# A change to a kernel

A Trainium2 kernel in Tile for eight cores. Each change is traced through the code before it is run; then its result is given, and at the end why.

## The inputs

From the reference program:

~~~python
kernel_name = 'mk_adaln_ffn_d1_seqx_r8_947eaa'
~~~

The reference program's inputs, by name, type and shape, before any split over the cores:

~~~text
x: bfloat16 [128, 32, 512]
cond_128: bfloat16 [128, 128]
L0_cond_W0: bfloat16 [128, 128]
L0_cond_b0: bfloat16 [128]
L0_cond_W1: bfloat16 [128, 128]
L0_cond_b1: bfloat16 [128]
L0_cond_W2: bfloat16 [128, 8]
L0_cond_b2: bfloat16 [8]
L0_cond_weight: bfloat16 [8, 32, 32, 1]
L0_cond_bias_k: bfloat16 [8, 32]
L0_ffn_W_base: bfloat16 [512, 512]
L0_ffn_b_base: bfloat16 [512]
L0_ffn_A_w: bfloat16 [16, 512]
L0_ffn_B_w: bfloat16 [512, 16]
L0_ffn_router_w: bfloat16 [8, 512]
L0_ffn_cores: bfloat16 [8, 16, 16]
~~~

## The kernel

This version passes the check below.

~~~python
import concourse.bass as bass
from concourse import mybir
from concourse.libnrt import PhysicalAddress, get_dma_mask_from_physical, logical_to_physical_core_id
BF = mybir.dt.bfloat16
F32 = mybir.dt.float32
ALU = mybir.AluOpType
ACTF = mybir.ActivationFunctionType
AX = mybir.AxisListType
PSUM = bass.MemoryType.PSUM
def input_shard_spec():
    return {
        "x": (("core_a", "core_b", "hbm"), None, None),
        "cond_128": (("core_a", "core_b", "hbm"), None),
    }
def _phys_of_rank(arm, rank):
    return logical_to_physical_core_id(arm.logical - arm.logical % 8 + rank, arm.node_id_4)
def _incoming(arm):
    return sum(get_dma_mask_from_physical(_phys_of_rank(arm, r), arm.pa.phys).bit_count() for r in range(1, 8))
def bc(ap, axis, n):
    ap = ap.unsqueeze(axis)
    shape = list(ap.shape)
    shape[axis] = n
    return ap.to_broadcast(shape)
def kernel(tc, ins, outs):
    nc = tc.nc
    V, S, G, T = nc.vector, nc.scalar, nc.gpsimd, nc.tensor
    out = outs[0]
    xv = ins["x"][:, :, :].rearrange("b c h -> (b c) h").rearrange("(t p) h -> p t h", p=128)
    Wv = ins["L0_ffn_W_base"][:, :].rearrange("(c p) d -> p c d", p=128)
    ov = out[:, :, :].rearrange("b c h -> (b c) h").rearrange("(r t p) h -> p r t h", p=128, t=4)
    with (
        tc.sbuf_pool(name="sb", bufs=1) as sb,
        tc.tile_pool(name="pt", bufs=2, space=PSUM) as pt,
        tc.tile_pool(name="pz", bufs=3, space=PSUM) as pz,
        tc.tile_pool(name="ps", bufs=3, space=PSUM) as ps,
    ):
        def tile(name, shape, dt=BF):
            return sb.tile(shape, dt, name=name)
        every = [tile(f"every{t}", [128, 8, 512]) for t in range(4)]
        mine = [tile(f"mine{t}", [128, 512]) for t in range(4)]
        emb = tile("emb", [16, 128])
        W0, W1 = tile("W0", [128, 128]), tile("W1", [128, 128])
        W2, b2r = tile("W2", [128, 8]), tile("b2r", [128, 8])
        b0, b1 = tile("b0", [128, 1]), tile("b1", [128, 1])
        wn, wbd = tile("wn", [128, 2, 32]), tile("wbd", [128, 2, 4, 32])
        bkp, Bk = tile("bkp", [128, 2]), tile("Bk", [128, 2, 128])
        xs = [tile(f"xs{t}", [128, 512]) for t in range(4)]
        ws = [tile(f"ws{j}", [128, 512]) for j in range(4)]
        ext_n = tile("ext_n", [128, 512])
        cor, Bw = tile("cor", [128, 16]), tile("Bw", [128, 4, 16])
        bbr = tile("bbr", [128, 512])
        ident, ones = tile("ident", [128, 128]), tile("ones", [128, 128])
        mask, fold = tile("mask", [128, 4, 32]), tile("fold", [128, 32])
        erep, rdiag = tile("erep", [128, 2, 4, 32]), tile("rdiag", [128, 16])
        warm = tile("warm", [128, 1], F32)
        h1 = tile("h1", [128, 128])
        WT = tile("WT", [128, 4, 4, 128])
        def dummies(n):
            p = pz.tile([128, 128], F32, name="p_dummy", tag="z")
            for _ in range(n):
                T.matmul(p[:], lhsT=ones[:], rhs=ones[:], start=True, stop=True)
        with tc.manual_schedule():
            nc.sync.dma_start(out=emb[:], in_=ins["cond_128"][:, :])
            nc.sync.dma_start(out=W0[:], in_=ins["L0_cond_W0"][:, :])
            nc.sync.dma_start(out=b0[:], in_=ins["L0_cond_b0"][:].unsqueeze(1))
            nc.sync.dma_start(out=W1[:], in_=ins["L0_cond_W1"][:, :])
            nc.sync.dma_start(out=b1[:], in_=ins["L0_cond_b1"][:].unsqueeze(1))
            V.memset(ident[:], 0.0)
            G.affine_select(out=ident[:], in_=ident[:], compare_op=ALU.not_equal, fill=1.0, base=0,
                            pattern=[[-1, 128]], channel_multiplier=1)
            G.dma_start(out=W2[:], in_=ins["L0_cond_W2"][:, :])
            G.dma_start(out=b2r[:], in_=ins["L0_cond_b2"][:].partition_broadcast(128))
            G.dma_start(out=wn[:], in_=ins["L0_cond_weight"][:, :, :, :].rearrange(
                "k o i u -> (k o) (i u)").rearrange("(c p) i -> p c i", p=128))
            G.dma_start(out=bkp[:], in_=ins["L0_cond_bias_k"][:, :].rearrange(
                "k o -> (k o)").rearrange("(c p) -> p c", p=128))
            G.dma_start(out=cor[:], in_=ins["L0_ffn_cores"][:, :, :].rearrange("e r q -> (e r) q"))
            G.dma_start(out=Bw[:], in_=ins["L0_ffn_B_w"][:, :].rearrange("(c p) r -> p c r", p=128))
            V.memset(ones[:], 1.0)
            V.memset(ext_n[:], 0.0)
            nc.sync.dma_start(out=ext_n[0:8, :], in_=ins["L0_ffn_router_w"][:, :])
            nc.sync.dma_start(out=ext_n[8:24, :], in_=ins["L0_ffn_A_w"][:, :])
            nc.sync.dma_start(out=ws[0][:], in_=Wv[:, 0, :])
            nc.sync.dma_start(out=ws[1][:], in_=Wv[:, 1, :])
            nc.sync.dma_start(out=xs[0][:], in_=xv[:, 0, :])
            nc.sync.dma_start(out=ws[2][:], in_=Wv[:, 2, :])
            nc.sync.dma_start(out=ws[3][:], in_=Wv[:, 3, :])
            nc.sync.dma_start(out=xs[1][:], in_=xv[:, 1, :])
            nc.sync.dma_start(out=bbr[:], in_=ins["L0_ffn_b_base"][:].partition_broadcast(128))
            nc.sync.dma_start(out=xs[2][:], in_=xv[:, 2, :])
            nc.sync.dma_start(out=xs[3][:], in_=xv[:, 3, :])
            S.activation(warm[:], ones[:, 0:1], ACTF.Gelu)
            V.memset(h1[:], 0.0)
            V.memset(erep[:], 0.0)
            V.memset(rdiag[:], 0.0)
            V.memset(mask[:], 0.0)
            for b in range(4):
                V.memset(mask[32 * b : 32 * b + 32, b, :], 1.0)
            with nc.allow_low_precision("sum of a 0/1 row"):
                V.tensor_reduce(fold[:], ident[:].rearrange("p (b i) -> p i b", b=4), axis=AX.X, op=ALU.add)
            dummies(14)
            p = ps.tile([128, 16], BF, name="p_emb", tag="s")
            T.transpose(p[:], emb[:], ident[0:16, 0:16])
            embT = tile("embT", [128, 16])
            V.tensor_copy(embT[:], p[:])
            dummies(2)
            p = ps.tile([128, 16], F32, name="p_h0", tag="s")
            T.matmul(p[:], lhsT=W0[:], rhs=embT[:], start=True, stop=True)
            h0 = tile("h0", [128, 16])
            S.activation(h0[:], p[:], ACTF.Gelu, bias=b0[:])
            dummies(7)
            p = ps.tile([128, 16], F32, name="p_h1", tag="s")
            T.matmul(p[:], lhsT=W1[:], rhs=h0[:], start=True, stop=True)
            S.activation(h1[:, 0:16], p[:], ACTF.Gelu, bias=b1[:])
            dummies(5)
            pl = ps.tile([128, 8], F32, name="p_l", tag="s")
            T.matmul(pl[:], lhsT=h1[:], rhs=W2[:], start=True, stop=False)
            T.matmul(pl[:], lhsT=ident[:], rhs=b2r[:], start=False, stop=True)
            nmax, ssum, rs = tile("nmax", [16, 1], F32), tile("ssum", [16, 1], F32), tile("rs", [16, 1], F32)
            e = tile("e", [16, 8], F32)
            V.tensor_reduce(nmax[:], pl[0:16, :], axis=AX.X, op=ALU.max, negate=True)
            S.activation(e[:], pl[0:16, :], ACTF.Exp, bias=nmax[:], accum_out=ssum[:])
            S.activation(erep[0:16].rearrange("p c k i -> p (c k) i"), bc(pl[0:16, :], 2, 32), ACTF.Exp, bias=nmax[:])
            pex = pt.tile([128, 4, 24], BF, name="p_ext", tag="t")
            for c in range(4):
                T.transpose(pex[:, c, :], ext_n[:, 128 * c : 128 * c + 128], ident[:, 0:24])
            ext = tile("ext", [128, 4, 136])
            V.tensor_copy(ext[:, :, 0:128].rearrange("p c (e r) -> p c e r", e=8), bc(pex[:, :, 8:24], 2, 8))
            V.tensor_copy(ext[:, :, 128:136], pex[:, :, 0:8])
            V.tensor_tensor(wbd[:], bc(wn[:], 2, 4), bc(mask[:], 1, 2), op=ALU.mult)
            dummies(4)
            def w_transpose(j, copy):
                p = pt.tile([128, 4, 128], BF, name=f"p_W{j}", tag="t")
                for c in range(4):
                    T.transpose(p[:, c, :], ws[j][:, 128 * c : 128 * c + 128], ident[:])
                copy(WT[:, j, :, :], p[:])
            pw = ps.tile([128, 2, 32], F32, name="p_w", tag="s")
            for c in range(2):
                T.matmul(pw[:, c, :], lhsT=wbd[:, c], rhs=fold[:], start=True, stop=True)
            wki = tile("wki", [128, 2, 32])
            V.reciprocal(rs[:], ssum[:])
            V.tensor_scalar(rdiag[0:16, :], ident[0:16, 0:16], rs[:], None, op0=ALU.mult)
            V.tensor_copy(wki[:], pw[:])
            w_transpose(0, S.copy)
            patt = ps.tile([128, 2, 16], F32, name="p_att", tag="s")
            for c in range(2):
                T.matmul(patt[:, c, :], lhsT=erep[:, c], rhs=rdiag[:], start=True, stop=True)
            w_transpose(1, S.copy)
            G.tensor_copy(Bk[:], bc(bkp[:], 2, 128))
            L = [tile(f"L{t}", [128, 2, 4, 32]) for t in range(4)]
            AT = [tile(f"AT{t}", [128, 4, 32]) for t in range(4)]
            yT = [tile(f"yT{t}", [128, 4, 128]) for t in range(4)]
            xb = [tile(f"xb{t}", [128, 512]) for t in range(4)]
            st = [dict() for _ in range(4)]
            att = tile("att", [128, 2, 16])
            def build_L(t):
                V.tensor_tensor(L[t][:], bc(patt[:, :, 4 * t : 4 * t + 4] if t == 0 else att[:, :, 4 * t : 4 * t + 4], 3, 32),
                                bc(bc(fold[:], 1, 4), 1, 2), op=ALU.mult)
            def agg(t):
                p = ps.tile([128, 32], F32, name=f"p_A{t}", tag="s")
                for c in range(2):
                    T.matmul(p[:], lhsT=L[t][:, c], rhs=wki[:, c, :], start=(c == 0), stop=(c == 1))
                V.tensor_tensor(AT[t][:], bc(p[:], 1, 4), mask[:], op=ALU.mult)
            def y_bias(t):
                st[t]["py"] = p = pz.tile([128, 4, 128], F32, name=f"p_y{t}", tag="z")
                for c in range(2):
                    T.matmul(p[:], lhsT=Bk[:, c, :], rhs=bc(L[t][:, c].rearrange("p b i -> p (b i)"), 1, 4),
                             start=(c == 0), stop=False)
            def y_main(t):
                p = st[t]["py"]
                a = AT[t][:].rearrange("p b o -> p (b o)")
                for c in range(4):
                    T.matmul(p[:, c, :], lhsT=xs[t][:, 128 * c : 128 * c + 128], rhs=a, start=False, stop=(c == 3))
                V.tensor_copy(yT[t][:, 0:2, :], p[:, 0:2, :])
                S.copy(yT[t][:, 2:4, :], p[:, 2:4, :])
            def route(t):
                s = st[t]
                s["pe"] = p = ps.tile([128, 136], F32, name=f"p_e{t}", tag="s")
                for c in range(4):
                    T.matmul(p[:], lhsT=yT[t][:, c, :], rhs=ext[:, c, :], start=(c == 0), stop=(c == 3))
                nm = tile(f"nm{t}", [128, 1], F32)
                sm = tile(f"sm{t}", [128, 1], F32)
                s["rc"], s["sm"], s["ex"] = tile(f"rc{t}", [128, 1], F32), sm, tile(f"ex{t}", [128, 8], F32)
                V.tensor_reduce(nm[:], p[:, 128:136], axis=AX.X, op=ALU.max, negate=True)
                S.activation(s["ex"][:], p[:, 128:136], ACTF.Exp, bias=nm[:], accum_out=sm[:])
            def weigh(t):
                s = st[t]
                V.reciprocal(s["rc"][:], s["sm"][:])
                s["Q"] = tile(f"Q{t}", [128, 8, 16])
                V.scalar_tensor_tensor(s["Q"][:], s["pe"][:, 0:128].rearrange("p (e r) -> p e r", e=8), s["rc"][:],
                                       bc(s["ex"][:], 2, 16), op0=ALU.mult, op1=ALU.mult)
            def base(t):
                st[t]["pm"] = pm = pz.tile([128, 512], F32, name=f"p_m{t}", tag="z")
                for c in range(4):
                    T.matmul(pm[:], lhsT=yT[t][:, c, :], rhs=WT[:, :, c, :], start=(c == 0), stop=False)
                T.matmul(pm[:, 256:512], lhsT=ident[:], rhs=xb[t][:, 256:512], start=False, stop=False)
            def finish(t):
                s = st[t]
                p = ps.tile([128, 128], BF, name=f"p_p{t}", tag="s")
                T.transpose(p[:], s["Q"][:].rearrange("p e r -> p (e r)"), ident[:])
                P = tile(f"P{t}", [128, 128])
                V.tensor_copy(P[:], p[:])
                pm = s["pm"]
                T.matmul(pm[:], lhsT=P[:], rhs=CB[:], start=False, stop=True)
                V.tensor_tensor(mine[t][:, 0:256], pm[:, 0:256], xb[t][:, 0:256], op=ALU.add)
                S.copy(mine[t][:, 256:512], pm[:, 256:512])
            build_L(0)
            agg(0)
            V.tensor_copy(att[:], patt[:])
            y_bias(0)
            w_transpose(2, S.copy)
            y_main(0)
            build_L(1)
            w_transpose(3, S.copy)
            agg(1)
            G.tensor_tensor(xb[0][:], xs[0][:], bbr[:], op=ALU.add)
            G.tensor_tensor(xb[1][:], xs[1][:], bbr[:], op=ALU.add)
            route(0)
            y_bias(1)
            CB = tile("CB", [128, 512])
            p = pt.tile([16, 128], BF, name="p_cor", tag="t")
            T.transpose(p[:], cor[:], ident[:])
            corT = tile("corT", [16, 128])
            S.copy(corT[:], p[:])
            p = pt.tile([16, 4, 128], BF, name="p_Bw", tag="t")
            for c in range(4):
                T.transpose(p[:, c, :], Bw[:, c, :], ident[:])
            BwT = tile("BwT", [16, 512])
            S.mul(BwT[:], p[:].rearrange("q c p -> q (c p)"), 2.0)
            y_main(1)
            weigh(0)
            base(0)
            p = pt.tile([128, 512], F32, name="p_CB", tag="t")
            T.matmul(p[:], lhsT=corT[:], rhs=BwT[:], start=True, stop=True)
            S.copy(CB[:], p[:])
            finish(0)
            build_L(2)
            build_L(3)
            agg(2)
            agg(3)
            for t in range(1, 4):
                route(t)
                if t < 3:
                    V.tensor_tensor(xb[t + 1][:], xs[t + 1][:], bbr[:], op=ALU.add)
                    y_bias(t + 1)
                    y_main(t + 1)
                weigh(t)
                base(t)
                finish(t)
        with tc.collective(replica_groups=[list(range(8))], shared_outs=[v[:] for v in every], sems=4) as cc:
            for arm in tc.SwitchCoreId([mybir.EngineType.Pool, mybir.EngineType.SP], n=512):
                rank = arm.logical % 8
                if rank == 0:
                    cc.wait_entry_barrier(synchronizes=[v[:] for v in every])
                    for t in range(4):
                        nc.sync.dma_start(out=ov[:, 0, t, :], in_=mine[t][:])
                        cc.wait_inc(cc.sems[t], _incoming(arm), acquire=[every[t][:]])
                        nc.sync.dma_start(out=ov[:, 1:8, t, :], in_=every[t][:, 1:8, :])
                else:
                    phys = _phys_of_rank(arm, 0)
                    dst = PhysicalAddress.from_phys(phys)
                    mask0 = get_dma_mask_from_physical(arm.pa.phys, phys)
                    for t in range(4):
                        cc.remote_dma(every[t][:, rank, :], mine[t][:], remote_sem=cc.sems[t],
                                      pid=dst.pnc, routing_id=dst.rid, dma_engine_mask=mask0)
~~~

## The check

Each version is built for the chip and then run in the instruction-level simulator with its race detector on. The run must end, and the outputs must be finite and agree with the reference within bounds. A version can fail by a data race, a semaphore race, a deadlock, NaN or inf, wrong values, a read of memory that it has not written, or a refusal by the build. The simulator fills memory that was never written with NaN and refuses most reads of bytes that still belong to an earlier tile. Tile gives a tile its slot at its first write; tiles of one tag take their slots in the order in which the code first writes them, while other ready work may be reordered; a deadlock over slots is found when the kernel is built. The race detector takes semaphore waits and drains, with what follows from them, as order. Queue order serves between TensorE's matmuls and transposes, except in the row-tile case below; on another engine it does not order a compute instruction's write after an earlier compute instruction's read, whatever the distance. It also counts as data races, when nothing orders them, two engines on one PSUM bank and 32-partition quadrant, reads included; two matmuls from different row tiles of one tiling mode into one bank and quadrant; and two Pool instructions in which different Q7 cores both read or both write the same 16 partitions, the cores being counted from each operand's start partition. A wait on an engine's compute instruction covers its earlier compute instructions. Most reads of SBUF or PSUM bytes last written under another tensor's name are refused, padding included.

## Change 1, to the kernel above

~~~diff
--- before.py
+++ after.py
@@ -30,9 +30,9 @@
     ov = out[:, :, :].rearrange("b c h -> (b c) h").rearrange("(r t p) h -> p r t h", p=128, t=4)
     with (
         tc.sbuf_pool(name="sb", bufs=1) as sb,
-        tc.tile_pool(name="pt", bufs=2, space=PSUM) as pt,
-        tc.tile_pool(name="pz", bufs=3, space=PSUM) as pz,
+        tc.tile_pool(name="pz", bufs=2, space=PSUM) as pz,
         tc.tile_pool(name="ps", bufs=3, space=PSUM) as ps,
+        tc.tile_pool(name="pt", bufs=1, space=PSUM) as pt,
     ):
         def tile(name, shape, dt=BF):
             return sb.tile(shape, dt, name=name)
@@ -55,10 +55,12 @@
         warm = tile("warm", [128, 1], F32)
         h1 = tile("h1", [128, 128])
         WT = tile("WT", [128, 4, 4, 128])
+        def pair(name, dt=F32):
+            return [pz.tile([128, 512 if dt == F32 else 1024], dt, name=f"{name}{h}", tag=f"z{h}") for h in "ab"]
         def dummies(n):
-            p = pz.tile([128, 128], F32, name="p_dummy", tag="z")
+            p = pt.tile([128, 512], F32, name="p_dummy", tag="t")[:, 0:128]
             for _ in range(n):
-                T.matmul(p[:], lhsT=ones[:], rhs=ones[:], start=True, stop=True)
+                T.matmul(p, lhsT=ones[:], rhs=ones[:], start=True, stop=True)
         with tc.manual_schedule():
             nc.sync.dma_start(out=emb[:], in_=ins["cond_128"][:, :])
             nc.sync.dma_start(out=W0[:], in_=ins["L0_cond_W0"][:, :])
@@ -115,25 +117,30 @@
             dummies(5)
             pl = ps.tile([128, 8], F32, name="p_l", tag="s")
             T.matmul(pl[:], lhsT=h1[:], rhs=W2[:], start=True, stop=False)
+            dummies(3)
             T.matmul(pl[:], lhsT=ident[:], rhs=b2r[:], start=False, stop=True)
             nmax, ssum, rs = tile("nmax", [16, 1], F32), tile("ssum", [16, 1], F32), tile("rs", [16, 1], F32)
             e = tile("e", [16, 8], F32)
             V.tensor_reduce(nmax[:], pl[0:16, :], axis=AX.X, op=ALU.max, negate=True)
             S.activation(e[:], pl[0:16, :], ACTF.Exp, bias=nmax[:], accum_out=ssum[:])
             S.activation(erep[0:16].rearrange("p c k i -> p (c k) i"), bc(pl[0:16, :], 2, 32), ACTF.Exp, bias=nmax[:])
-            pex = pt.tile([128, 4, 24], BF, name="p_ext", tag="t")
+            pex = ps.tile([128, 4, 24], BF, name="p_ext", tag="s")
             for c in range(4):
                 T.transpose(pex[:, c, :], ext_n[:, 128 * c : 128 * c + 128], ident[:, 0:24])
             ext = tile("ext", [128, 4, 136])
             V.tensor_copy(ext[:, :, 0:128].rearrange("p c (e r) -> p c e r", e=8), bc(pex[:, :, 8:24], 2, 8))
             V.tensor_copy(ext[:, :, 128:136], pex[:, :, 0:8])
             V.tensor_tensor(wbd[:], bc(wn[:], 2, 4), bc(mask[:], 1, 2), op=ALU.mult)
-            dummies(4)
+            dummies(5)
             def w_transpose(j, copy):
-                p = pt.tile([128, 4, 128], BF, name=f"p_W{j}", tag="t")
+                p = pz.tile([128, 4, 256], BF, name=f"p_W{j}", tag="zab"[0] + "ab"[j % 2])
+                p = p[:].rearrange("p a b -> p (a b)")[:, 0:512].rearrange("p (c q) -> p c q", c=4)
                 for c in range(4):
                     T.transpose(p[:, c, :], ws[j][:, 128 * c : 128 * c + 128], ident[:])
-                copy(WT[:, j, :, :], p[:])
+                if copy is not None:
+                    copy(WT[:, j, :, :], p)
+                return p
+            pW0 = w_transpose(0, None)
             pw = ps.tile([128, 2, 32], F32, name="p_w", tag="s")
             for c in range(2):
                 T.matmul(pw[:, c, :], lhsT=wbd[:, c], rhs=fold[:], start=True, stop=True)
@@ -141,11 +148,11 @@
             V.reciprocal(rs[:], ssum[:])
             V.tensor_scalar(rdiag[0:16, :], ident[0:16, 0:16], rs[:], None, op0=ALU.mult)
             V.tensor_copy(wki[:], pw[:])
-            w_transpose(0, S.copy)
+            S.copy(WT[:, 0, :, :], pW0)
+            w_transpose(1, S.copy)
             patt = ps.tile([128, 2, 16], F32, name="p_att", tag="s")
             for c in range(2):
                 T.matmul(patt[:, c, :], lhsT=erep[:, c], rhs=rdiag[:], start=True, stop=True)
-            w_transpose(1, S.copy)
             G.tensor_copy(Bk[:], bc(bkp[:], 2, 128))
             L = [tile(f"L{t}", [128, 2, 4, 32]) for t in range(4)]
             AT = [tile(f"AT{t}", [128, 4, 32]) for t in range(4)]
@@ -154,30 +161,35 @@
             st = [dict() for _ in range(4)]
             att = tile("att", [128, 2, 16])
             def build_L(t):
-                V.tensor_tensor(L[t][:], bc(patt[:, :, 4 * t : 4 * t + 4] if t == 0 else att[:, :, 4 * t : 4 * t + 4], 3, 32),
+                a = patt if t == 0 else att
+                V.tensor_tensor(L[t][:], bc(a[:, :, 4 * t : 4 * t + 4], 3, 32),
                                 bc(bc(fold[:], 1, 4), 1, 2), op=ALU.mult)
             def agg(t):
-                p = ps.tile([128, 32], F32, name=f"p_A{t}", tag="s")
+                st[t]["pA"] = p = ps.tile([128, 32], F32, name=f"p_A{t}", tag="s")
                 for c in range(2):
                     T.matmul(p[:], lhsT=L[t][:, c], rhs=wki[:, c, :], start=(c == 0), stop=(c == 1))
-                V.tensor_tensor(AT[t][:], bc(p[:], 1, 4), mask[:], op=ALU.mult)
+            def mask_A(t):
+                V.tensor_tensor(AT[t][:], bc(st[t]["pA"][:], 1, 4), mask[:], op=ALU.mult)
             def y_bias(t):
-                st[t]["py"] = p = pz.tile([128, 4, 128], F32, name=f"p_y{t}", tag="z")
-                for c in range(2):
-                    T.matmul(p[:], lhsT=Bk[:, c, :], rhs=bc(L[t][:, c].rearrange("p b i -> p (b i)"), 1, 4),
-                             start=(c == 0), stop=False)
+                st[t]["py"] = pair(f"p_y{t}")
+                for p in st[t]["py"]:
+                    for c in range(2):
+                        T.matmul(p[:, 0:256], lhsT=Bk[:, c, :], rhs=bc(L[t][:, c].rearrange("p b i -> p (b i)"), 1, 2),
+                                 start=(c == 0), stop=False)
             def y_main(t):
-                p = st[t]["py"]
                 a = AT[t][:].rearrange("p b o -> p (b o)")
                 for c in range(4):
-                    T.matmul(p[:, c, :], lhsT=xs[t][:, 128 * c : 128 * c + 128], rhs=a, start=False, stop=(c == 3))
-                V.tensor_copy(yT[t][:, 0:2, :], p[:, 0:2, :])
-                S.copy(yT[t][:, 2:4, :], p[:, 2:4, :])
+                    T.matmul(st[t]["py"][c // 2][:, 128 * (c % 2) : 128 * (c % 2) + 128],
+                             lhsT=xs[t][:, 128 * c : 128 * c + 128], rhs=a, start=False, stop=(c % 2 == 1))
+            def y_evac(t):
+                pa, pb = st[t]["py"]
+                V.tensor_copy(yT[t][:, 0:2, :], pa[:, 0:256].rearrange("p (c q) -> p c q", c=2))
+                S.copy(yT[t][:, 2:4, :], pb[:, 0:256].rearrange("p (c q) -> p c q", c=2))
             def route(t):
                 s = st[t]
                 s["pe"] = p = ps.tile([128, 136], F32, name=f"p_e{t}", tag="s")
-                for c in range(4):
-                    T.matmul(p[:], lhsT=yT[t][:, c, :], rhs=ext[:, c, :], start=(c == 0), stop=(c == 3))
+                for i, c in enumerate((2, 3, 0, 1)):
+                    T.matmul(p[:], lhsT=yT[t][:, c, :], rhs=ext[:, c, :], start=(i == 0), stop=(i == 3))
                 nm = tile(f"nm{t}", [128, 1], F32)
                 sm = tile(f"sm{t}", [128, 1], F32)
                 s["rc"], s["sm"], s["ex"] = tile(f"rc{t}", [128, 1], F32), sm, tile(f"ex{t}", [128, 8], F32)
@@ -190,62 +202,77 @@
                 V.scalar_tensor_tensor(s["Q"][:], s["pe"][:, 0:128].rearrange("p (e r) -> p e r", e=8), s["rc"][:],
                                        bc(s["ex"][:], 2, 16), op0=ALU.mult, op1=ALU.mult)
             def base(t):
-                st[t]["pm"] = pm = pz.tile([128, 512], F32, name=f"p_m{t}", tag="z")
-                for c in range(4):
-                    T.matmul(pm[:], lhsT=yT[t][:, c, :], rhs=WT[:, :, c, :], start=(c == 0), stop=False)
-                T.matmul(pm[:, 256:512], lhsT=ident[:], rhs=xb[t][:, 256:512], start=False, stop=False)
-            def finish(t):
+                st[t]["pm"] = pm = pair(f"p_m{t}")
+                for h in range(2):
+                    for c in range(4):
+                        T.matmul(pm[h][:, 0:256], lhsT=yT[t][:, c, :], rhs=WT[:, 2 * h : 2 * h + 2, c, :],
+                                 start=(c == 0), stop=False)
+                T.matmul(pm[1][:, 0:256], lhsT=ident[:], rhs=xb[t][:, 256:512], start=False, stop=False)
+            def turn(t):
                 s = st[t]
                 p = ps.tile([128, 128], BF, name=f"p_p{t}", tag="s")
                 T.transpose(p[:], s["Q"][:].rearrange("p e r -> p (e r)"), ident[:])
-                P = tile(f"P{t}", [128, 128])
-                V.tensor_copy(P[:], p[:])
+                s["P"] = tile(f"P{t}", [128, 128])
+                V.tensor_copy(s["P"][:], p[:])
+            def finish(t):
+                s = st[t]
                 pm = s["pm"]
-                T.matmul(pm[:], lhsT=P[:], rhs=CB[:], start=False, stop=True)
-                V.tensor_tensor(mine[t][:, 0:256], pm[:, 0:256], xb[t][:, 0:256], op=ALU.add)
-                S.copy(mine[t][:, 256:512], pm[:, 256:512])
+                T.matmul(pm[1][:, 0:256], lhsT=s["P"][:], rhs=CB[:, 256:512], start=False, stop=True)
+                T.matmul(pm[0][:, 0:256], lhsT=s["P"][:], rhs=CB[:, 0:256], start=False, stop=True)
+                S.copy(mine[t][:, 256:512], pm[1][:, 0:256])
+                V.tensor_tensor(mine[t][:, 0:256], pm[0][:, 0:256], xb[t][:, 0:256], op=ALU.add)
             build_L(0)
+            V.tensor_copy(att[:], patt[:])
             agg(0)
-            V.tensor_copy(att[:], patt[:])
+            mask_A(0)
+            w_transpose(2, S.copy)
             y_bias(0)
-            w_transpose(2, S.copy)
-            y_main(0)
             build_L(1)
-            w_transpose(3, S.copy)
-            agg(1)
-            G.tensor_tensor(xb[0][:], xs[0][:], bbr[:], op=ALU.add)
-            G.tensor_tensor(xb[1][:], xs[1][:], bbr[:], op=ALU.add)
-            route(0)
-            y_bias(1)
-            CB = tile("CB", [128, 512])
+            pW3 = w_transpose(3, None)
             p = pt.tile([16, 128], BF, name="p_cor", tag="t")
             T.transpose(p[:], cor[:], ident[:])
             corT = tile("corT", [16, 128])
-            S.copy(corT[:], p[:])
+            G.tensor_copy(corT[:], p[:])
+            y_main(0)
+            agg(1)
+            y_evac(0)
+            mask_A(1)
+            G.tensor_copy(WT[:, 3, :, :], pW3)
+            G.tensor_tensor(xb[0][:], xs[0][:], bbr[:], op=ALU.add)
+            G.tensor_tensor(xb[1][:], xs[1][:], bbr[:], op=ALU.add)
             p = pt.tile([16, 4, 128], BF, name="p_Bw", tag="t")
             for c in range(4):
                 T.transpose(p[:, c, :], Bw[:, c, :], ident[:])
             BwT = tile("BwT", [16, 512])
             S.mul(BwT[:], p[:].rearrange("q c p -> q (c p)"), 2.0)
+            route(0)
+            y_bias(1)
             y_main(1)
-            weigh(0)
-            base(0)
+            y_evac(1)
+            CB = tile("CB", [128, 512])
             p = pt.tile([128, 512], F32, name="p_CB", tag="t")
             T.matmul(p[:], lhsT=corT[:], rhs=BwT[:], start=True, stop=True)
             S.copy(CB[:], p[:])
+            weigh(0)
+            base(0)
+            turn(0)
             finish(0)
             build_L(2)
             build_L(3)
             agg(2)
             agg(3)
+            mask_A(2)
+            mask_A(3)
             for t in range(1, 4):
                 route(t)
                 if t < 3:
                     V.tensor_tensor(xb[t + 1][:], xs[t + 1][:], bbr[:], op=ALU.add)
                     y_bias(t + 1)
                     y_main(t + 1)
+                    y_evac(t + 1)
                 weigh(t)
                 base(t)
+                turn(t)
                 finish(t)
         with tc.collective(replica_groups=[list(range(8))], shared_outs=[v[:] for v in every], sems=4) as cc:
             for arm in tc.SwitchCoreId([mybir.EngineType.Pool, mybir.EngineType.SP], n=512):
~~~

### Trace

1. The hunks, in order.
 - Pools: `pt` goes from 2 slots to 1, `pz` from 3 to 2 and now carries tags `za` and `zb`; `ps` stays at 3.
 - `pair` makes two one-bank tiles; `dummies` moves to `pt` tag `t`.
 - `dummies(3)` goes between the two `pl` matmuls; `p_ext` moves to `ps`; `dummies(4)` becomes 5.
 - `w_transpose` takes its tile from `pz`, may skip its copy, and returns the PSUM view; W0's copy is delayed.
 - `agg` is split from `mask_A`; `y_bias`, `y_main`, `y_evac` and `base` work on two banks of 256 columns; `route` changes chunk order; `finish` is split by `turn`.
 - Main order is rearranged; `corT` and `WT[:, 3]` are now filled by `G.tensor_copy`.

2. Bank count. `pair` uses tags `za` and `zb`, and `w_transpose` uses `"zab"[0] + "ab"[j % 2]`, which is `"z"` plus `a` or `b`, so the tags agree. `pz` is 2 tags x 2 slots = 4 banks, `ps` 3, `pt` 1: 8 in all, which equals the 8 banks. A BF tile `[128, 4, 256]` is 2048 bytes per partition, one bank; an F32 tile of 512 columns is also 2048. Space closes.

3. `dummies` now holds an access pattern, `pt.tile(...)[:, 0:128]`, and passes `p` unsliced to the matmul. That is a valid operand. Between the two `pl` matmuls the dummy start flag clears only the dummy's own bank, a different one from `pl`, so the `pl` sum is kept.

4. Slots of `ps`. Order of first writes: p_emb, p_h0, p_h1, p_l, p_ext, p_w, p_att, p_A0, p_A1, p_e0. Does p_att starve? It needs the slot of p_l, whose last readers are the two Exp activations and the reduce, all issued earlier. p_A0 needs p_ext's slot, freed by the two `ext` copies. p_A1 needs p_w's, freed by `wki`. p_e0 needs p_att's, freed by `V.tensor_copy(att[:], patt[:])` and `build_L(0)`. No cycle.

5. Slots of `za`: W0, W2, y0a, y1a, m0a, y2a, m1a, y3a, m2a, m3a. With 2 slots y0a waits for the copy `S.copy(WT[:, 0, :, :], pW0)`, y1a for W2's S.copy, m0a for `y_evac(0)`, y2a for `y_evac(1)`, m1a for `finish(0)`. Each is issued before the later first write. The last, m3a, waits on `finish(1)` or `y_evac(3)`, both earlier.

6. Slots of `zb`: W1, y0b, W3, y1b, m0b. W3 needs W1's slot, released by its S.copy. y1b needs y0b's slot, released by `y_evac(0)`. m0b needs W3's, released by `G.tensor_copy(WT[:, 3, :, :], pW3)`, which precedes `base(0)` in the code. No cycle on slots. `pt` with one slot: dummies, p_cor, p_Bw, p_CB, each read before the next tile's first write.

7. Accumulation in the split groups. In `y_bias` each bank gets its own start on c = 0 over columns 0 to 255; `y_main` adds two 128-column blocks with `start=False`, so the bits are set and the values add. `c // 2` sends 0 and 1 to bank a, 2 and 3 to bank b, and `y_evac` writes them to chunks 0:2 and 2:4. In `base`, h = 0 takes `WT[:, 0:2, c, :]`, 256 columns, and h = 1 takes 2:4. The residual goes to `pm[1]` and `finish` adds CB's matching halves. The sums agree with the earlier version.

8. `route` order 2, 3, 0, 1 uses `i` for start and stop, so the start flag is on the first matmul issued. Fine.

9. Operand legality of the new copies. `p` in `G.tensor_copy(corT[:], p[:])` is `pt.tile([16, 128], BF, name="p_cor", tag="t")`, and `pt` is opened with `space=PSUM`. The engine is `G = nc.gpsimd`. Is a Pool read of PSUM possible? The Trainium skill's PSUM page says GpSimd has no PSUM read or write port, and that any GpSimd op with a PSUM operand fails the back end's verifier with "GPSIMD Instructions cannot access PSUM". The instruction names its engine, so no engine choice moves it elsewhere.

10. A second case: `G.tensor_copy(WT[:, 3, :, :], pW3)`. `pW3` comes from `w_transpose(3, None)`, a view of a `pz` tile, also `space=PSUM`. The same rule refuses it. The operands of the other Pool copy and of the Pool adds, `xs`, `bbr`, `xb`, `bkp` and `Bk`, come from the SBUF pool, so they are legal; only these two copies break the rule.

11. Remaining new reads. `mask_A(t)` reads `st[t]["pA"]` after `agg(t)`; `finish` reads `s["P"]` after `turn` and `CB` after its S.copy in program order. `y_evac` reads by V from bank a and S from bank b, so the two engines no longer share a bank there. Nothing fails earlier.

12. Weighing. Slots, banks, flags and indices close. The two Pool copies out of PSUM are certain on every schedule, as they are a static property of the instruction, and they are met while the kernel is being built, before any simulation. The forecast is a refusal by the build, at `G.tensor_copy(corT[:], p[:])`, with `pW3`'s copy failing for the same reason.

Verdict before the run: the build refuses it (chance of passing: 3 in 100).

### Result

The version was refused by the build.

~~~text
ValueError: I-325 (InstTensorCopy): ins[0], tensor 'p_cor_322', is in PSUM, which the Pool engine (nc.gpsimd) cannot read or write, and the compiler refuses it. Issue this instruction on nc.vector or nc.scalar, or give it a tensor in SBUF
~~~

## Trying a fix

Steps 9 and 10 found it: I-325, an InstTensorCopy on nc.gpsimd, has ins[0] 'p_cor_322' in PSUM, and the copy of pW3 repeats the slip. Both need an engine that reads PSUM; nc.vector keeps them off the scalar queue, as the change wanted.

~~~diff
--- before.py
+++ after.py
@@ -233,10 +233,10 @@
             T.transpose(p[:], cor[:], ident[:])
             corT = tile("corT", [16, 128])
-            G.tensor_copy(corT[:], p[:])
+            V.tensor_copy(corT[:], p[:])
             y_main(0)
             agg(1)
             y_evac(0)
             mask_A(1)
-            G.tensor_copy(WT[:, 3, :, :], pW3)
+            V.tensor_copy(WT[:, 3, :, :], pW3)
             G.tensor_tensor(xb[0][:], xs[0][:], bbr[:], op=ALU.add)
             G.tensor_tensor(xb[1][:], xs[1][:], bbr[:], op=ALU.add)
~~~

VectorE may read PSUM in bfloat16 and write SBUF, and each copy has a single input. The places stay: the corT copy precedes the first write of p_Bw in the one pt slot, and the pW3 copy precedes the first write of p_y1b and base(0). Each waits only for transposes issued earlier, so no slot cycle arises. The bank total stays 8. The risk is a fault in the reordered part that the refusal hid. Chance of passing: 90 in 100.

The patched version passed the check.

The run confirms that the two evacuations on `nc.vector` satisfy the build, and that no slot deadlock, race or wrong value appears in the check; the patched version was not run on a chip. The patch cures the fault and keeps both copies at their places. It gives up only the use of Pool for them, adding two copies to the vector queue. `S.copy` at either line would be another mend, at the scalar queue's expense.

## Why change 1 failed

The rule comes from the Trainium skill's PSUM page and from the build's refusal: the Pool engine can neither read nor write PSUM. It is static, so no schedule or slot order bears on it. In the passing kernel both evacuations ran on the Scalar engine, as `S.copy(corT[:], p[:])` and `w_transpose(3, S.copy)`, and that engine reaches PSUM.

On a chip. The build refuses this version, so no program exists and nothing reaches a chip.

The trace in hindsight. The forecast was right. Step 9 decided it; step 12 also named the `corT` copy as the one met first. Step 10's second fault, the `pW3` copy, is real by the same rule, though the message names only the first; the patched version mends both.

Step 5 has a slip. It says that m3a "waits on `finish(1)` or `y_evac(3)`". With two `za` slots and the order y3a, m2a, m3a, the release needed is y3a's, by `y_evac(3)`; `finish(1)` releases m1a, which m2a needs. Step 6 has another: it says that each `pt` tile is read before the next one's first write, but the dummy tiles are never read, and their slot is freed after their last matmul. The conclusion that no slot cycle exists is unaffected.

The refusal itself settled none of the slot and sum checks of steps 2 to 8. The patched version changes only the engine of two copies and passed, which bears out their conclusions for its tile order and sums.

To carry over. When a change puts an instruction on `nc.gpsimd`, trace each operand, read or written, views returned by helpers included, back to the pool that made it; one opened with `space=PSUM` is refused.
